# A change to a kernel

A Trainium2 kernel in raw Bass. Each change is traced through the code before it is run; then its result is given, and at the end why.

## The inputs

From the reference program:

~~~python
kernel_name = 'mk_flamingo_gated_d2_seqx_r4_d79ab9'
~~~

The reference program's inputs, by name, type and shape:

~~~text
x: float32 [16, 256, 256]
ctx_1024: float32 [16, 77, 256]
mask_Bx1xSxS2_if1: int32 [16, 1, 256, 77]
mask_1x1xSxS2_ik0: int32 [1, 1, 256, 77]
g_xattn: float32 [2]
g_ffn: float32 [2]
L0_xattn_Wq: float32 [256, 256]
L0_xattn_Wk: float32 [256, 256]
L0_xattn_Wv: float32 [256, 256]
L0_xattn_Wo: float32 [256, 256]
L0_xattn_bo: float32 [256]
L0_ffn_gate_w: float32 [8, 256]
L0_ffn_gate_up_w: float32 [8, 2048, 256]
L0_ffn_down_w: float32 [8, 256, 1024]
L1_xattn_wq_w: float32 [256, 256]
L1_xattn_wq_b: float32 [256]
L1_xattn_wk_w: float32 [256, 256]
L1_xattn_wk_b: float32 [256]
L1_xattn_wv_w: float32 [256, 256]
L1_xattn_wv_b: float32 [256]
L1_xattn_wo_w: float32 [256, 256]
L1_xattn_wo_b: float32 [256]
L1_ffn_w_freq_real: float32 [256, 256]
L1_ffn_w_freq_imag: float32 [256, 256]
L1_ffn_bias: float32 [256]
~~~

## The kernel

This version passes the check below. Parts that the changes do not touch are left out, as marked.

~~~python
from contextlib import ExitStack
import numpy as np
import concourse.bass as bass
from concourse import mybir
F32 = mybir.dt.float32
F16 = mybir.dt.float16
BF16 = mybir.dt.bfloat16
I32 = mybir.dt.int32
U32 = mybir.dt.uint32
ALU = mybir.AluOpType
ACT = mybir.ActivationFunctionType
AX = mybir.AxisListType.X
P = 128
NB, S, D = 16, 256, 256
S2 = 77
H, DH = 16, 16
KC = D // P
QT = S // P
HC = H // KC
E, F = 8, 1024
FC = F // P
TILES = 2 * NB + E
CAP = NB * S + S
SCALE = 64.0
INV = 1.0 / SCALE
BIG = 2.0 ** 100
EPS = 1e-5
ROOT = 0.25
# ... lines 29 to 34 left out
C_ID, C_UT, C_ONE, C_SEL, C_IOTA, C_BASE, C_MH = 0, 128, 256, 384, 392, 400, 408
C_END = C_MH + H * S2
# ... lines 37 to 42 left out
        self.layer, self._half = layer, half
# ... lines 44 to 46 left out
def at(layer, i):
    return Batch(layer, i, i // 2, i % 2)
# ... lines 49 to 60 left out
class Chain:
    def __init__(self, eng, sem, per, i, wait=None):
        self.eng, self.sem, self.per, self.i, self.k = eng, sem, per, i, 0
        self.wait = wait or type(eng).wait_ge
    def link(self, ins):
        self.k += 1
        assert self.k <= self.per, self.sem
        ins.then_inc(self.sem, 1)
        self.wait(self.eng, self.sem, self.i * self.per + self.k)
    def end(self):
        assert self.k == self.per, (self.k, self.per)
def build(nc, a, out):
# ... lines 73 to 76 left out
    x1_d = nc.dram_tensor("x1_scratch", (NB * S, D), F32, kind="Internal").ap()
    xs_d = nc.dram_tensor("expert_in", (E * CAP, D), F32, kind="Internal").ap()
    ys_d = nc.dram_tensor("expert_out", (TILES * S, D), F32, kind="Internal").ap()
    def rows(dram, start):
        return dram[bass.ds(start, S), :].rearrange("(p t) d -> p t d", t=QT)
# ... lines 82 to 84 left out
    with ExitStack() as ctx:
        def sb(name, shape, dt):
            return ctx.enter_context(nc.sbuf_tensor(name, shape, dt))
        def sem(name):
            return ctx.enter_context(nc.semaphore(name))
# ... lines 90 to 93 left out
        cst = sb("cst", [P, C_END], F32)
# ... lines 95 to 104 left out
        we_flat = sb("we", [P, 2, 3 * 2 * 2048], F16)
        we = we_flat[:].rearrange("p b (k i n) -> p b k i n", k=3, i=2)
# ... lines 107 to 178 left out
        shift = sb("shift", [P, E], F32)
        slotx = sb("slotx", [P, NB * QT * 2], F32)
        slott = sb("slott", [P, NB * QT * 2], F32)
        slotz = sb("slotz", [P, NB * QT * 2], F32)
        tbl = sb("tbl", [1, 2 * E + 1], I32)
        zeros = sb("zeros", [P, QT, D], F32)
        wes = sb("wes", [P, 1, 2048], F32)
# ... lines 186 to 209 left out
        s.root = sem("root")
# ... lines 211 to 229 left out
        s.maxima = sem("maxima")
# ... lines 231 to 233 left out
        s.weights = sem("weights")
# ... lines 235 to 274 left out
        s.root_after_step = sem("root_after_step")
        s.combine_step = sem("combine_step")
        s.places_recalled = sem("places_recalled")
        s.padding_zeroed = sem("padding_zeroed")
        s.tiles_counted = sem("tiles_counted")
# ... lines 280 to 285 stand in the diff
        s.tile_high = sem("tile_high")
        s.tile_low = sem("tile_low")
        s.gate_up = sem("gate_up")
        s.gelu = sem("gelu")
        s.product = sem("product")
# ... lines 291 to 295 left out
        s.count_step = sem("count_step")
        used = []
        def wait_apart(eng, which, value):
            eng.wait_ge(which, value)
            if not isinstance(value, int):
# ... lines 301 to 304 left out
                else:
                    eng.tensor_tensor(cell[0:1, n:n + 1], cell[0:1, 1:2], cell[0:1, 1:2], ALU.add)
# ... lines 307 to 317 left out
        def weights_low(eng, b, g):
            if eng is nc.gpsimd:
                wait_apart(eng, s.weights, b.n * GP + g + 1)
            else:
                eng.wait_ge(s.weights, b.n * GP + g + 1)
            eng.tensor_tensor(pr[0:S2, g % 4, 1], pr32[0:S2, g % 2], pr[0:S2, g % 4, 0],
                              ALU.subtract).then_inc(low_done(b, g)[0], 1)
        block = ctx.enter_context(nc.Block())
        @block.sync
        def _(sp):
            def load(b):
                src = (x_d, x1_d)[b.layer]
                sp.dma_start(xin[:, b.par], rows(src, b.i * S)).then_inc(s_xin[b.par], 16)
                msk = rows(m0_d, b.i * S) if b.layer == 0 else rows(m1_d, 0)
                sp.dma_start(mraw[:, b.par], msk).then_inc(s_xin[b.par], 16)
            load(at(0, 0))
            sp.dma_start(cst[:], a["consts"]).then_inc(s.consts_in, 16)
# ... lines 335 to 353 left out
            def step0(b, front, tail, pre, ld):
# ... lines 355 to 358 left out
            def keep(b):
                sp.wait_ge(s.row_update, b.n + 1)
                sp.dma_start(rows(x1_d, b.i * S), x1[:, b.par]).then_inc(s_x1st[b.par], 16)
            free_and_load(at(0, 2))
            sp.wait_ge(s.pool_setup, 8)
            for k in range(5):
                n = TILES * S // P // 5
                dst = ys_d.rearrange("(k p t) d -> k p t d", k=5, p=P)[k]
                sp.dma_start(dst, zeros[:, 0:1].to_broadcast([P, n, D])).then_inc(s.table_zeroed, 16)
            steps(sp, 0, step0)
            keep(at(0, 15))
            for k in range(2):
                sp.wait_ge(s_x1st[k], 16 * (NB // 2))
            sp.wait_ge(s.tiles_counted, 1)
            for k in range(2):
                sp.wait_ge(s_scat[k], 64 * (NB // 2))
            sp.wait_ge(s.padding_zeroed, 16 * E)
            with sp.Fori(0, E) as e:
                t0 = sp.value_load(tbl[0:1, bass.ds(e, 1)], min_val=0, max_val=TILES)
                t1 = sp.value_load(tbl[0:1, bass.ds(e + 1, 1)], min_val=1, max_val=TILES)
                with sp.Fori(t0, t1) as g:
                    sp.wait_ge(s.tile_turned, g + 1)
                    row = tile_row(e, g, t0)
                    sp.dma_start(xs, rows(xs_d, row)).then_inc(s.tile_in, 16)
            tend = sp.value_load(tbl[0:1, E:E + 1], min_val=1, max_val=TILES)
            sp.wait_ge(s.tile_turned, tend + 1)
            sp.dma_start(xs, rows(xs_d, 0)).then_inc(s.tile_in, 16)
            def step1(b, front, tail, pre, ld):
# ... lines 387 to 390 left out
            def store(b):
                sp.wait_ge(s.final_rows, b.i + 1)
                sp.dma_start(rows(out_d, b.i * S), ob[:, b.par]).then_inc(s_ost[b.par], 16)
            for i in range(3):
                free_and_load(at(1, i))
            steps(sp, 1, step1)
            store(at(1, 15))
            for k in range(2):
                sp.wait_ge(s_ost[k], 16 * (NB // 2))
# ... lines 400 to 406 stand in the diff
                pool.tensor_tensor(we[:, par, part, 1], stage, we[:, par, part, 0],
                                   ALU.subtract).then_inc(s.expert_weights, 1)
            def fetch(expert, part):
                if part < 2:
                    src = a["guT"][bass.ds(expert * D + part * P, P), :]
                else:
                    src = a["dnT"][bass.ds(expert * F, F), :].rearrange("(c p) n -> p c n", p=P)
                dst = wes[:, 0] if part < 2 else wes[:, 0].rearrange("p (c n) -> p c n", c=FC)
                pool.dma_start(dst, src).then_inc(s.expert_weights_in, 16)
            def ln_root(kind, count, done, b):
                ch = Chain(pool, (s.root_step, s.root_after_step)[kind], 1, b.n)
                wait_apart(pool, done, b.n + 1)
                ch.link(pool.tensor_scalar(ve[:, kind], mv[:, kind, :, 1], EPS, 1.0, ALU.add, ALU.mult))
                pool.tensor_tensor(rstd[:, kind], ve[:, kind], mhalf[:], ALU.pow).then_inc(count, 1)
            def base(b):
# ... lines 422 to 424 left out
                if not (isinstance(b.n, int) and b.n < 2):
                    pool.wait_ge(s.row_update, b.n - 1)
                pool.tensor_tensor(xb[:, b.par], xin[:, b.par],
                                   bias[:, b.layer].unsqueeze(1).to_broadcast([P, QT, D]),
                                   ALU.add).then_inc(s.residual_base, 1)
# ... lines 430 to 432 left out
            def root(b):
                ln_root(0, s.root, s.variance, b)
            def kdiag(b, k):
                if k == 0:
                    wait_apart(pool, s.keys_out, b.n + 1)
                    if not (isinstance(b.n, int) and b.n < 1):
                        wait_apart(pool, s.keys_diagonal, 2 * b.n)
                    pool.tensor_copy(kp[:, 0], kf[:]).then_inc(s.keys_split, 1)
                else:
                    pool.wait_ge(s.keys_split, 2 * b.n + 1)
                    pool.tensor_tensor(kp[:, 1], kf[:], kp[:, 0], ALU.subtract).then_inc(s.keys_split, 1)
                pool.wait_ge(s.keys_split, 2 * b.n + (k + 1))
                if k == 0 and not (isinstance(b.n, int) and b.n < 2):
                    pool.wait_ge(s.scores, GP * (b.n - 1))
                for c in range(KC):
                    ins = pool.tensor_tensor(
                        kbd[:, b.par, k, c],
                        kp[:, k, c].unsqueeze(1).to_broadcast([P, HC, S2]),
                        cst[:, C_SEL:C_SEL + HC].unsqueeze(2).to_broadcast([P, HC, S2]), ALU.mult)
                ins.then_inc(s.keys_diagonal, 1)
            def scatter(b, t):
                if t == 0:
                    wait_apart(pool, s.placed, b.i + 1)
                for k in range(2):
                    pool.indirect_dma_start(
                        out=xs_d, out_offset=bass.IndirectOffsetOnAxis(
                            ap=slot[:, b.par, 2 * t + k:2 * t + k + 1], axis=0),
                        in_=h2[:, b.par, t], in_offset=None).then_inc(s_scat[b.par], 16)
            def gather(b):
                wait_apart(pool, s.places_recalled, b.i + 1)
                for t in range(QT):
                    for k in range(2):
                        pool.indirect_dma_start(
                            out=yg[:, b.par, t, k], out_offset=None, in_=ys_d,
                            in_offset=bass.IndirectOffsetOnAxis(
                                ap=slot[:, b.par, 2 * t + k:2 * t + k + 1], axis=0)).then_inc(s_gat[b.par], 16)
            def residual3(b):
                pool.wait_ge(s.row_update, b.n + 1)
                if not (isinstance(b.i, int) and b.i < 2):
                    pool.wait_ge(s.final_rows, b.i - 1)
                pool.tensor_tensor(x3b[:, b.par], x1[:, b.par],
                                   bias[:, 2].unsqueeze(1).to_broadcast([P, QT, D]),
                                   ALU.add).then_inc(s.final_base, 1)
            def step(b, front, tail, pre, ld):
# ... lines 477 to 482 stand in the diff
                if ld and b.layer == 1:
                    gather(b.after(3))
                if tail:
                    ln_root(1, s.root_after, s.variance_after, pv)
                if tail and b.layer == 1:
                    residual3(pv)
                if late:
                    scatter(b.after(-2), 1)
                if pre:
                    root(b.after(2))
                w_low(b, 5)
                w_low(b, 6)
# ... lines 495 to 506 stand in the diff
            pool.memset(bm[:], 0.0).then_inc(s.pool_setup, 1)
            pool.memset(nfT[:], 0.0).then_inc(s.pool_setup, 1)
            pool.memset(bqz[:], 0.0).then_inc(s.pool_setup, 1)
            pool.memset(vaug[:, :, 0], 1.0).then_inc(s.pool_setup, 1)
            pool.memset(vaug[:, :, 1], 0.0).then_inc(s.pool_setup, 1)
            pool.wait_ge(s.pool_setup, 8)
            pool.wait_ge(s.consts_in, 16)
            pool.wait_ge(s.dve_setup, 3)
            root(at(0, 0))
            kdiag(at(0, 0), 0)
            kdiag(at(0, 0), 1)
# ... lines 518 to 534 stand in the diff
                    pool.wait_ge(s.expert_weights, chunk)
                    if not first and part == 0:
                        gone = pool.value_load(tbl[0:1, bass.ds(e - 1, 1)], min_val=1, max_val=TILES)
                        pool.wait_ge(s.down, gone * FC + FC)
                    fetch(e, part)
                    wait_apart(pool, s.expert_weights_in, (chunk + 1) * 16)
                    weights(chunk, part, par)
            expert(1, 1, True)
            with pool.Fori(1, E // 2) as pair:
                expert(pair * 2, 0)
                expert(pair * 2 + 1, 1)
# ... lines 546 to 554 stand in the diff
            root(at(1, 1))
            steps(pool, 1, step)
            ln_root(1, s.root_after, s.variance_after, at(1, 15))
            residual3(at(1, 15))
        @block.scalar
        def _(act):
            def h_hi(b):
                act.wait_ge(s.normed_turned, b.n + 1)
                act.activation(hT[:, 0], b_t[:].rearrange("p (c n) -> p c n", c=KC),
                               ACT.Copy).then_inc(s.normed_high, 1)
            def h_norm(b):
                act.wait_ge(s.query_scale, b.n + 1)
                if not (isinstance(b.n, int) and b.n < 1):
                    act.wait_ge(s.normed_turned, b.n)
                for t in range(QT):
                    ins = act.activation(h[:, t], xin[:, b.par, t], ACT.Identity,
                                         bias=nq[:, t:t + 1], scale=rq[:, t:t + 1])
                ins.then_inc(s.normed, 1)
            def h2_norm(b):
                act.wait_ge(s.after_shift, b.n + 1)
                if b.layer == 0:
                    if not (isinstance(b.i, int) and b.i < 2):
                        act.wait_ge(s_scat[b.par], b.own * 64)
                else:
                    if not (isinstance(b.i, int) and b.i < 2):
                        act.wait_ge(s.normed_after_turned, b.n - 1)
                for t in range(QT):
                    ins = act.activation(h2[:, b.par, t], x1[:, b.par, t], ACT.Identity,
                                         bias=nr[:, t:t + 1], scale=rstd[:, 1, t:t + 1])
                ins.then_inc(s.normed_after, 1)
            def q_hi(b):
                act.wait_ge(s.queries, b.n + 1)
                if not (isinstance(b.n, int) and b.n < 2):
                    act.wait_ge(s.scores, GP * (b.n - 1))
                act.activation(qT[:, b.par, 0], b_proj[:].rearrange("p (c n) -> p c n", c=KC),
                               ACT.Copy, scale=INV).then_inc(s.queries_high, 1)
            def k_out(b):
                act.wait_ge(s.keys_values, b.n + 1)
                if not (isinstance(b.n, int) and b.n < 1):
                    act.wait_ge(s.keys_split, 2 * b.n)
                for c in range(KC):
                    ins = act.activation(kf[:, c], b_small[:, c * S2:(c + 1) * S2], ACT.Identity,
                                         bias=bkq[:, c:c + 1] if b.layer else 0.0, scale=INV)
                ins.then_inc(s.keys_out, 1)
            def m_out(b):
                act.wait_ge(s.mask_turned, b.n + 1)
                act.activation(mrhs[:], b_top[0:MK, 384:512].bitcast(BF16), ACT.Copy).then_inc(s.mask_ready, 1)
            def expo(b, g):
                act.wait_ge(s.scores, b.n * GP + g + 1)
                if not (isinstance(b.n, int) and b.n * GP + g < 2):
                    act.wait_ge(*(low_done(b, g - 2) if g >= 2 else low_done(b.after(-1), g - 2 + GP)))
                if not (isinstance(b.n, int) and b.n * GP + g < 4):
                    act.wait_ge(s.weighted_values, b.n * GP + (g - 3))
                act.activation(pr32[0:S2, g % 2], b_s[g % 2][0:S2, :], ACT.Exp, scale=ROOT)
                act.activation(pr[0:S2, g % 4, 0], b_s[g % 2][0:S2, :], ACT.Exp,
                               scale=ROOT).then_inc(s.weights, 1)
            def v_hi(b):
                act.wait_ge(s.values_out, b.n + 1)
                if not (isinstance(b.n, int) and b.n < 2):
                    act.wait_ge(s.weighted_values, GP * (b.n - 1))
                act.activation(vaug[0:S2, b.par, 0, :, 0:DH], v32[0:S2], ACT.Copy).then_inc(s.values_high, 1)
            def tail_out(b):
                act.wait_ge(s.normed_after_turned, b.n + 1)
                src = b_t[:].rearrange("p (c n) -> p c n", c=KC)
                dst = h2T[:] if b.layer == 0 else h2s[:, 0]
                act.activation(dst, src, ACT.Copy).then_inc(s.normed_after_high, 1)
            def a_hi(b):
# ... lines 622 to 627 stand in the diff
                if tail:
                    a_hi(pv)
                expo(b, 1)
                if front:
                    v_hi(nx)
                expo(b, 2)
                if front:
                    h_hi(nx)
                expo(b, 3)
                expo(b, 4)
                if front:
                    q_hi(nx)
# ... lines 640 to 643 left out
                    tail_out(pv)
                expo(b, 6)
                expo(b, 7)
                if pre:
                    h_norm(b.after(2))
                if front:
# ... lines 650 to 655 stand in the diff
                if k == 0:
                    act.wait_ge(s.attention_weights_in, 16 * NW)
                act.activation(wat[:, k, 0].rearrange("p c n -> p (c n)"), wst[:, k], ACT.Copy,
                               scale=SCALE).then_inc(s.act_setup, 1)
            act.wait_ge(s.context_in, 16)
            act.activation(ctxs[:, 0], ctx32, ACT.Copy).then_inc(s.act_setup, 1)
            act.wait_ge(s.pool_setup, 6)
            act.activation(bqz[0:1, 0], bqrow[0:1, :], ACT.Copy, scale=SCALE).then_inc(s.act_setup, 1)
            for k in range(2):
                act.wait_ge(s.fourier_product, k + 1)
                act.activation(afT[:, k], b_f[k][:].rearrange("p (c n) -> p c n", c=KC),
                               ACT.Copy).then_inc(s.fourier_read, 1)
            act.wait_ge(s.fourier_product, 3)
            act.activation(mf[:, 0], b_f[2][:].rearrange("p (c n) -> p c n", c=KC), ACT.Copy,
                           scale=SCALE / D).then_inc(s.fourier_read, 1)
            h_norm(at(0, 0))
            h_hi(at(0, 0))
            k_out(at(0, 0))
            v_hi(at(0, 0))
            q_hi(at(0, 0))
            k_out(at(0, 1))
            h_norm(at(0, 1))
            m_out(at(0, 0))
            steps(act, 0, step)
# ... lines 680 to 688 stand in the diff
                               ACT.Copy).then_inc(s.tile_high, 1)
            act.wait_ge(s.credits_given, 1)
            act.wait_ge(s.table_zeroed, 16 * 5)
            x_hi(0)
            with act.Fori(0, E) as e:
                t0 = act.value_load(tbl[0:1, bass.ds(e, 1)], min_val=0, max_val=TILES)
                t1 = act.value_load(tbl[0:1, bass.ds(e + 1, 1)], min_val=1, max_val=TILES)
                with act.Fori(t0, t1) as g:
                    for fc in range(FC):
                        act.wait_ge(s.gate_up, g * FC + (fc + 1))
                        act.wait_ge(s.product, g * FC + (fc + 7))
                        act.activation(ge[:, fc % 2], bank[1 + fc % 3][:, 0:S], ACT.Gelu,
                                       scale=INV).then_inc(s.gelu, 1)
                    x_hi(g + 1)
                    act.wait_ge(s.down, g * FC + 2 * FC)
                    act.wait_ge(s.expert_rows_stored, g * 16 + 16)
                    for t in range(QT):
                        act.activation(ysb[:, t], bank[4 + t][:, 0:D], ACT.Copy,
# ... lines 707 to 717 stand in the diff
            h_norm(at(1, 1))
            m_out(at(1, 0))
            steps(act, 1, step)
            a_hi(at(1, 15))
            h2_norm(at(1, 15))
            tail_out(at(1, 15))
        @block.vector
        def _(dve):
            def stats(kind, src, sem_done, b, par):
                ch = Chain(dve, (s.stats_step, s.stats_after_step)[kind], 1, b.n, wait_apart)
                dve.bn_stats(st[:, kind, 0], src[:, par, 0])
                ch.link(dve.bn_stats(st[:, kind, 1], src[:, par, 1]))
                dve.bn_aggr(mv[:, kind, 0], st[:, kind, 0])
                dve.bn_aggr(mv[:, kind, 1], st[:, kind, 1]).then_inc(sem_done, 1)
            def pre_stats(b):
                dve.wait_ge(s_xin[b.par], 32 * (b.half + 1))
                if b.layer == 1:
                    dve.wait_ge(s_gat[b.par], b.own * 64 + 64)
                    dve.tensor_copy(wcur[:, b.par], wtok[:, bass.ds(b.i, 1)].rearrange(
                        "p o t k -> p (o t k)")).then_inc(s.combine_step, 1)
                    dve.wait_ge(s.combine_step, b.i * 3 + 1)
                    for k in range(2):
                        for t in range(QT):
                            ins = dve.scalar_tensor_tensor(
                                xin[:, b.par, t], yg[:, b.par, t, k],
                                wcur[:, b.par, 2 * t + k:2 * t + k + 1], xin[:, b.par, t],
                                ALU.mult, ALU.add)
# ... lines 745 to 747 left out
                if b.layer == 1:
                    dve.tensor_copy(zeros[:, 0, 0:1], wcur[:, b.par, 0:1]).then_inc(s.experts_added, 1)
            def mask_flags(b):
                ch = Chain(dve, s.mask_step, 3, b.n)
                ch.link(dve.tensor_scalar(eqf[:], mraw[:, b.par], 0, None, ALU.is_equal))
                ch.link(dve.tensor_reduce(full[:], eqf[:], AX, ALU.min))
                dve.tensor_scalar(nbig[:], full[:], BIG, -BIG, ALU.mult, ALU.add)
                ch.link(dve.tensor_scalar(nf[:], full[:], -1.0, 1.0, ALU.mult, ALU.add))
            def mask_rows(b, first=False):
                if not first:
                    dve.wait_ge(s.mask_turned, b.n)
                dve.tensor_tensor(bm[:, :, 0:S2], eqf[:],
                                  nbig[:].unsqueeze(2).to_broadcast([P, QT, S2]), ALU.mult)
            def pre_norm(b, first=False):
                ch = Chain(dve, s.norm_step, 1, b.n)
                dve.wait_ge(s.root, b.n + 1)
                if not first:
                    dve.wait_ge(s.normed, b.n)
                ch.link(dve.tensor_tensor(rq[:], rstd[:, 0], nf[:], ALU.mult))
                dve.scalar_tensor_tensor(nq[:], mv[:, 0, :, 0], -1.0, rq[:],
                                         ALU.mult, ALU.mult).then_inc(s.query_scale, 1)
            def low(dst, hi, src, done, hi_done, n, scale):
                dve.wait_ge(hi_done, n + 1)
                dve.scalar_tensor_tensor(dst, src[:].rearrange("p (c n) -> p c n", c=KC), scale, hi,
                                         ALU.mult, ALU.subtract).then_inc(done, 1)
            def v_out(b):
                dve.wait_ge(s.keys_out, b.n + 1)
                if not (isinstance(b.n, int) and b.n < 1):
                    dve.wait_ge(s.values_low, b.n)
                dst = v32[0:S2]
                src = b_small[0:S2, 160:416].rearrange("p (h d) -> p h d", h=H)
                if b.layer == 0:
                    dve.tensor_scalar(dst, src, INV, None, ALU.mult).then_inc(s.values_out, 1)
                else:
                    dve.scalar_tensor_tensor(dst, src, INV,
                                             bias[0:S2, 3].rearrange("p (h d) -> p h d", h=H),
                                             ALU.mult, ALU.add).then_inc(s.values_out, 1)
            def v_low(b):
                dve.wait_ge(s.values_high, b.n + 1)
                dve.tensor_tensor(vaug[0:S2, b.par, 1, :, 0:DH], v32[0:S2], vaug[0:S2, b.par, 0, :, 0:DH],
                                  ALU.subtract).then_inc(s.values_low, 1)
# ... lines 789 to 791 left out
            def maxima(b, g):
                dve.wait_ge(s.top_scores, b.n * GP + g + 1)
                t, q = g // 4, g % 4
                dve.tensor_reduce(bm[:, t, MROW + 4 * q:MROW + 4 * q + 4],
                                  a_place(g).rearrange("p (h k) -> p h k", h=4),
                                  AX, ALU.max).then_inc(s.maxima, 1)
            def normalise(b):
                dve.wait_ge(s.weighted_values, GP * (b.n + 1))
                if not (isinstance(b.n, int) and b.n < 1):
                    dve.wait_ge(s.attended_turned, b.n)
                ch = Chain(dve, s.attended_step, 1, b.n)
# ... lines 803 to 805 left out
                for t in range(QT):
                    ins = dve.tensor_tensor(att[:, t].rearrange("p (h d) -> p h d", h=H), o[t][:, :, 0:DH],
                                            rden[:, t].unsqueeze(2).to_broadcast([P, H, DH]), ALU.mult)
                ins.then_inc(s.attended, 1)
            def residual(b):
# ... lines 811 to 815 left out
                elif not (isinstance(b.i, int) and b.i < 2):
                    dve.wait_ge(s.final_base, b.i - 1)
                gate = tgs[:, b.layer:b.layer + 1]
                dve.scalar_tensor_tensor(x1[:, b.par], b_proj[:].rearrange("p (t n) -> p t n", t=QT), gate,
                                         xb[:, b.par], ALU.mult, ALU.add).then_inc(s.row_update, 1)
                dve.wait_ge(s.row_update, b.n + 1)
                stats(1, x1, s.variance_after, b, b.par)
            def renorm(b):
                dve.wait_ge(s.root_after, b.n + 1)
                dve.scalar_tensor_tensor(nr[:], mv[:, 1, :, 0], -1.0, rstd[:, 1],
                                         ALU.mult, ALU.mult).then_inc(s.after_shift, 1)
            def route(b):
                ch = Chain(dve, s.route_step, 5, b.i, wait_apart)
                dve.wait_ge(s.logits, b.i + 1)
                ch.link(dve.tensor_copy(lg[:], b_proj[:, 0:QT * E].rearrange("p (t e) -> p t e", t=QT)))
                dve.max(top[:, 0], lg[:, 0])
                ch.link(dve.max(top[:, 1], lg[:, 1]))
                dve.max_index(topi[:, 0], top[:, 0], lg[:, 0])
                ch.link(dve.max_index(topi[:, 1], top[:, 1], lg[:, 1]))
                dve.tensor_tensor(gap[:, bass.ds(b.i, 1)].rearrange("p o t -> p (o t)"),
                                  top[:, :, 1], top[:, :, 0], ALU.subtract)
                ch.link(dve.tensor_copy(topf[:], topi[:]))
                for k in range(2):
                    ins = dve.tensor_tensor(oh[:, :, k],
                                            cst[:, C_IOTA:C_IOTA + E].unsqueeze(1).to_broadcast([P, QT, E]),
                                            topf[:, :, k:k + 1].to_broadcast([P, QT, E]), ALU.is_equal)
                ch.link(ins)
                dve.tensor_tensor(pick[:], oh[:, :, 0], oh[:, :, 1], ALU.add).then_inc(s.picked, 1)
                ch.end()
            def place(b):
                ch = Chain(dve, s.place_step, 4, b.i)
                dve.wait_ge(s.prefix, b.i + 1)
                ch.link(dve.tensor_tensor(rank[:], b_proj[:, 16:32].rearrange("p (t e) -> p t e", t=QT),
                                          carry[:].unsqueeze(1).to_broadcast([P, QT, E]), ALU.add))
                dve.tensor_tensor(carry[:], carry[:], b_proj[:, 32:40], ALU.add)
                for k in range(2):
                    ins = dve.tensor_tensor(sel2[:, :, k], oh[:, :, k], rank[:], ALU.mult)
                ch.link(ins)
                ch.link(dve.tensor_reduce(slotf[:], sel2[:], AX, ALU.add))
                if not (isinstance(b.i, int) and b.i < 2):
                    dve.wait_ge(s_scat[b.par], b.own * 64)
                ch.link(dve.tensor_copy(slot[:, b.par], slotf[:].rearrange("p t k -> p (t k)")))
                dve.tensor_copy(slots[:, bass.ds(b.i, 1)].rearrange("p o k -> p (o k)"),
                                slot[:, b.par]).then_inc(s.placed, 1)
                ch.end()
            def recall(b):
                if not (isinstance(b.i, int) and b.i < 2):
                    dve.wait_ge(s_gat[b.par], b.own * 64)
                dve.tensor_copy(slot[:, b.par],
                                slots[:, bass.ds(b.i, 1)].rearrange("p o k -> p (o k)")).then_inc(s.places_recalled, 1)
            def finish(b):
                dve.wait_ge(s.fourier_out, b.i + 1)
                dve.wait_ge(s.final_base, b.i + 1)
                if not (isinstance(b.i, int) and b.i < 2):
                    dve.wait_ge(s_ost[b.par], b.own * 16)
                dve.scalar_tensor_tensor(ob[:, b.par], b_proj[:].rearrange("p (t n) -> p t n", t=QT),
                                         tgs[:, 3:4], x3b[:, b.par], ALU.mult, ALU.add).then_inc(s.final_rows, 1)
# ... lines 873 to 880 left out
            def step(b, front, tail, pre, ld):
                nx, pv = b.after(1), b.after(-1)
# ... lines 883 to 888 left out
                if front:
                    v_low(nx)
                w_low(b, 2)
                if front:
                    front_low(nx)
                if tail:
                    residual(pv)
                w_low(b, 3)
                w_low(b, 4)
                if tail:
# ... lines 899 to 909 stand in the diff
                if pre and b.layer == 0:
                    mask_flags(b.after(2))
                if front:
                    maxima(nx, 2)
                    maxima(nx, 3)
# ... lines 915 to 920 left out
                if front:
                    maxima(nx, 4)
                    maxima(nx, 5)
                if pre:
                    pre_norm(b.after(2))
                if front:
                    maxima(nx, 6)
                w_low(b, 7)
                if front:
                    maxima(nx, 7)
                normalise(b)
                if tail and b.layer == 0:
                    place(pv)
                if pre:
# ... lines 935 to 940 stand in the diff
            dve.tensor_copy(oneb[:], cst[:, C_ONE:C_ONE + P])
            dve.tensor_copy(carry[:], cst[:, C_BASE:C_BASE + E])
            dve.tensor_copy(mhead[:], cst[0:MK, C_MH:C_END].rearrange("p (h k) -> p h k", h=H)).then_inc(s.consts_in, 1)
            dve.wait_ge(s.act_setup, 1)
            dve.tensor_scalar(tgs[:], tg[:], INV, None, ALU.mult)
            for k, g in ((0, 0), (1, 1), (2, 3)):
                dve.tensor_scalar(bias[:, k], bias[:, k], tg[:, g:g + 1], None, ALU.mult).then_inc(s.dve_setup, 1)
            for k in range(NW):
                dve.wait_ge(s.act_setup, k + 2)
                dve.scalar_tensor_tensor(wat[:, k, 1].rearrange("p c n -> p (c n)"), wst[:, k], SCALE,
                                         wat[:, k, 0].rearrange("p c n -> p (c n)"),
                                         ALU.mult, ALU.subtract).then_inc(s.dve_setup, 1)
            dve.wait_ge(s.act_setup, NW + 2)
            dve.tensor_tensor(ctxs[:, 1], ctx32, ctxs[:, 0], ALU.subtract).then_inc(s.dve_setup, 1)
            dve.wait_ge(s.act_setup, NW + 3)
            dve.scalar_tensor_tensor(bqz[0:1, 1], bqrow[0:1, :], SCALE, bqz[0:1, 0],
                                     ALU.mult, ALU.subtract).then_inc(s.dve_setup, 1)
            dve.wait_ge(s.fourier_read, 3)
            dve.scalar_tensor_tensor(mf[:, 1], b_f[2][:].rearrange("p (c n) -> p c n", c=KC), SCALE / D,
                                     mf[:, 0], ALU.mult, ALU.subtract).then_inc(s.dve_setup, 1)
# ... lines 961 to 971 left out
            for g in range(GP):
                maxima(at(0, 0), g)
            mask_flags(at(0, 1))
            pre_norm(at(0, 1))
            mask_rows(at(0, 1))
            steps(dve, 0, step)
            a_low(at(0, 15))
            residual(at(0, 15))
# ... lines 980 to 986 stand in the diff
            ch.link(dve.tensor_scalar(ntf[:], nti2[:], 1.0, None, ALU.max))
            ch.link(dve.memset(tsf[:], 0.0))
            ch.link(dve.memset(eqf[:, 0, 0:E], 1.0))
            ch.link(dve.tensor_tensor_scan(tsf[:, 1:E + 1], eqf[:, 0, 0:E], ntf[:], 0.0,
                                           ALU.mult, ALU.add))
            ch.link(dve.tensor_copy(tbl[0:1, 0:E + 1], tsf[0:1]))
# ... lines 993 to 1003 stand in the diff
            dve.wait_ge(s.gap_exponential, 2)
            ch.link(dve.tensor_scalar(wone[:], wexp[:], 1.0, None, ALU.add))
            ch.link(dve.reciprocal(wone[:], wone[:]))
            ch.link(dve.tensor_scalar(wtok[:, :, :, 0], wone[:], tg[:, 2:3], None, ALU.mult))
            dve.tensor_tensor(wtok[:, :, :, 1], wtok[:, :, :, 0], wexp[:], ALU.mult).then_inc(s.token_weights, 1)
# ... lines 1009 to 1014 left out
            def x_low(g):
                dve.wait_ge(s.tile_high, g + 1)
                dve.tensor_tensor(xT[:, 1], b_t[:].rearrange("p (c n) -> p c n", c=KC), xT[:, 0],
                                  ALU.subtract).then_inc(s.tile_low, 1)
            dve.wait_ge(s.tiles_counted, 1)
            x_low(0)
            with dve.Fori(0, E) as e:
                t0 = dve.value_load(tbl[0:1, bass.ds(e, 1)], min_val=0, max_val=TILES)
                t1 = dve.value_load(tbl[0:1, bass.ds(e + 1, 1)], min_val=1, max_val=TILES)
                with dve.Fori(t0, t1) as g:
                    for fc in range(FC):
                        dve.wait_ge(s.gelu, g * FC + (fc + 1))
                        dve.scalar_tensor_tensor(a32[:, fc % 2], bank[1 + fc % 3][:, S:2 * S], INV,
                                                 ge[:, fc % 2], ALU.mult, ALU.mult).then_inc(s.product, 1)
                        dve.wait_ge(s.product, g * FC + (fc + 9))
                        dve.wait_ge(s.down, g * FC + (fc + 5))
                        dve.tensor_copy(act16[:, fc % 4, 0], a32[:, fc % 2]).then_inc(s.activation, 1)
                        dve.wait_ge(s.activation, g * (2 * FC) + (2 * fc + 1))
                        dve.tensor_tensor(act16[:, fc % 4, 1], a32[:, fc % 2], act16[:, fc % 4, 0],
                                          ALU.subtract).then_inc(s.activation, 1)
# ... lines 1035 to 1051 left out
            for g in range(GP):
                maxima(at(1, 0), g)
# ... lines 1054 to 1061 left out
        def _(pe):
            def turn(dst, src):
                for c in range(KC):
                    for t in range(QT):
                        last = pe.transpose(dst[:, c * S + t * P:c * S + (t + 1) * P],
                                            src[:, t, c * P:(c + 1) * P], ident)
# ... lines 1068 to 1074 left out
            def proj_q(b):
                pe.wait_ge(s.normed_low, b.n + 1)
                for m in range(KC):
                    n = 0
                    total = 6 + (2 if b.layer else 0)
                    if b.layer:
                        for k in range(2):
                            pe.matmul(b_proj[:, m * S:(m + 1) * S], bqz[:, k, m * P:(m + 1) * P], nfT[:],
# ... lines 1083 to 1091 left out
            def proj_kv(b):
                for m in range(KC):
                    for n, (c, i, j) in enumerate([(c, i, j) for c in range(KC) for i, j in PASSES]):
                        pe.matmul(b_small[:, m * S2:(m + 1) * S2],
                                  wat[:, 4 * b.layer + 1, i, c, m * P:(m + 1) * P],
                                  ctxs[:, j, c, bass.ds(b.i * S2, S2)], start=n == 0, stop=n == 5)
                for n, (c, i, j) in enumerate([(c, i, j) for c in range(KC) for i, j in PASSES]):
                    last = pe.matmul(b_small[0:S2, 160:416], ctxs[:, i, c, bass.ds(b.i * S2, S2)],
                                     wat[:, 4 * b.layer + 2, j, c], start=n == 0, stop=n == 5)
                last.then_inc(s.keys_values, 1)
            def top_scores(b, g):
# ... lines 1103 to 1109 left out
                elif g == 1:
                    pe.wait_ge(s.values_out, b.n + (2 if isinstance(b.i, int) and b.i == 0 else 1))
                else:
                    pe.wait_ge(s.maxima, b.n * GP + (g - 1))
# ... lines 1114 to 1117 left out
            def t_mask(b):
                pe.wait_ge(s.maxima, GP * (b.n + 1))
# ... lines 1120 to 1123 left out
            def scores(b, g):
# ... lines 1125 to 1128 left out
                if g >= 2:
                    pe.wait_ge(s.weights, b.n * GP + (g - 1))
# ... lines 1131 to 1177 left out
            def step(b, front, tail, pre, ld):
                nx, pv = b.after(1), b.after(-1)
# ... lines 1180 to 1206 left out
                if tail:
                    if front:
                        pe.wait_ge(s.normed_low, nx.n + 1)
# ... lines 1210 to 1215 left out
                if tail:
                    pe.wait_ge(s.normed_after_high, pv.n + 1)
                    if front:
                        pe.wait_ge(s.queries_low, nx.n + 1)
# ... lines 1220 to 1224 left out
                if front:
                    top_scores(nx, 4)
                    top_scores(nx, 5)
                scores(b, 7)
                values(b, 5)
                if front:
                    top_scores(nx, 6)
                values(b, 6)
                if front:
                    top_scores(nx, 7)
# ... lines 1235 to 1237 left out
                if front:
                    t_mask(nx)
                if pre:
                    pe.wait_ge(s.maxima, GP * (nx.n + 1))
                    proj_kv(b.after(2))
# ... lines 1243 to 1259 left out
            proj_kv(b0)
            proj_q(b0)
            pe.wait_ge(s.values_out, 1)
            proj_kv(at(0, 1))
# ... lines 1264 to 1269 left out
            pe.wait_ge(s.placed, NB - 1)
            proj_o(last0)
            t_h2(last0)
            pe.wait_ge(s.normed_after_high, NB)
            logits(last0)
            prefix(last0)
            pe.wait_ge(s.tiles_counted, 1)
            pe.wait_ge(s.credits_given, 1)
            def t_x(g):
                pe.wait_ge(s.tile_in, g * 16 + 16)
                turn(b_t, xs).then_inc(s.tile_turned, 1)
            gate_up = we
            def up(par, g, fc):
                pe.wait_ge(s.product, g * FC + ((fc + 6) if fc >= 3 else (7, 8, 6)[fc]))
                for half in range(2):
                    col = half * F + fc * P
                    for n, (c, i, j) in enumerate([(c, i, j) for c in range(KC) for i, j in PASSES]):
                        last = pe.matmul(bank[1 + fc % 3][:, half * S:(half + 1) * S],
# ... lines 1288 to 1290 left out
            def down(par, g, fc):
                if fc == 0:
                    pe.wait_ge(s.expert_rows, g * 2 + 2)
                pe.wait_ge(s.activation, g * (2 * FC) + (2 * fc + 2))
                for t in range(QT):
                    for n, (i, j) in enumerate(PASSES):
                        last = pe.matmul(bank[4 + t][:, 0:D], act16[:, fc % 4, i, t * P:(t + 1) * P],
                                         we[:, par, 2, j, fc * D:(fc + 1) * D],
                                         start=fc == 0 and n == 0, stop=fc == FC - 1 and n == 2)
                last.then_inc(s.down, 1)
            t_x(0)
            with pe.Fori(0, E // 2) as pair:
                for par in range(2):
                    e = pair * 2 + par
                    t0 = pe.value_load(tbl[0:1, bass.ds(e, 1)], min_val=0, max_val=TILES)
                    t1 = pe.value_load(tbl[0:1, bass.ds(e + 1, 1)], min_val=1, max_val=TILES)
                    with pe.Fori(t0, t1) as g:
                        pe.wait_ge(s.expert_weights, e * 3 + 3)
                        pe.wait_ge(s.tile_low, g + 1)
                        up(par, g, 0)
# ... lines 1311 to 1321 stand in the diff
                last = pe.transpose(b_top[0:1, 384 + 64 * t:384 + 64 * (t + 1)].bitcast(BF16),
# ... lines 1323 to 1329 stand in the diff
            for g in range(GP):
                top_scores(b1, g)
            t_mask(b1)
            steps(pe, 1, step)
            last1 = at(1, 15)
            t_att(last1)
            pe.wait_ge(s.final_rows, NB - 1)
            proj_o(last1)
            t_h2(last1)
            pe.wait_ge(s.normed_after_low, NB)
            token_major(h2s, mf, s.fourier_out)
def tables():
    c = np.zeros((P, C_END), np.float32)
# ... lines 1343 to 1348 left out
    c[:, C_BASE:C_BASE + E] = np.arange(E) * CAP
    m = np.zeros((P, H, S2), np.float32)
# ... lines 1351 to 1357 left out
def kernel(**inputs):
# ... lines 1359 to 1362 left out
    laid = {
        "x": arr["x"], "mask0": arr["mask_Bx1xSxS2_if1"], "mask1": arr["mask_1x1xSxS2_ik0"],
        "consts": consts, "dcos": dcos, "dsin": dsin, "dnsin": tables()[2] * np.float32(-1),
        "ctxT": arr["ctx_1024"].transpose(2, 0, 1).reshape(D, NB * S2),
# ... lines 1367 to 1385 left out
    out = nc.dram_tensor("out_0", (NB, S, D), F32, kind="ExternalOutput").ap()
# ... lines 1387 to 1389 left out
~~~

## The check

Each version is built for the chip and then run in the instruction-level simulator with its race detector on. The run must end, and the outputs must be finite and agree with the reference within bounds. A version can fail by a data race, a semaphore race, a deadlock, NaN or inf, wrong values, a read of memory that it has not written, or a refusal by the build. The simulator fills memory that was never written with NaN and refuses most reads of bytes that still belong to an earlier tile.

## Change 1, to the kernel above

~~~diff
--- before.py
+++ after.py
@@ -280,6 +280,7 @@
         s.gap_exponential = sem("gap_exponential")
         s.expert_weights_in = sem("expert_weights_in")
         s.expert_weights = sem("expert_weights")
+        s.first_high = sem("first_high")
         s.split_step = sem("split_step")
         s.tile_turned = sem("tile_turned")
         s.tile_in = sem("tile_in")
@@ -400,7 +401,7 @@
         @block.gpsimd
         def _(pool):
             def weights(chunk, part, par, waited=None):
-                ch = Chain(pool, s.split_step, 2, chunk, wait_apart)
+                ch = Chain(pool, s.split_step, 2, chunk - 3, wait_apart)
                 stage = wes[:, 0]
                 ch.link(pool.tensor_scalar(stage, stage, SCALE, 1.0, ALU.mult, ALU.mult))
                 ch.link(pool.tensor_copy(we[:, par, part, 0], stage))
@@ -477,6 +478,9 @@
                 pv = b.after(-1)
                 if front:
                     kdiag(b.after(1), 0)
+                if b.layer == 0 and isinstance(b.i, int) and b.i in (14, 15):
+                    pool.wait_ge(s.expert_weights, b.i - 13)
+                    fetch(0, b.i - 13)
                 late = b.layer == 0 and not (isinstance(b.i, int) and b.i < 2)
                 if late:
                     scatter(b.after(-2), 0)
@@ -495,12 +499,6 @@
                 if front:
                     kdiag(b.after(1), 1)
                     base(b.after(1))
-                if b.layer == 0 and isinstance(b.i, int) and b.i in (13, 14):
-                    part = b.i - 12
-                    pool.wait_ge(s.expert_weights, part)
-                    fetch(0, part)
-                    pool.wait_ge(s.expert_weights_in, 16 * (part + 1))
-                    weights(part, part, 0)
             pool.memset(cell[0:1, 1:2], 0.0).then_inc(s.pool_setup, 1)
             pool.memset(mhalf[:], -0.5).then_inc(s.pool_setup, 1)
             pool.memset(zeros[:], 0.0).then_inc(s.pool_setup, 1)
@@ -518,17 +516,12 @@
             base(at(0, 0))
             root(at(0, 1))
             fetch(0, 0)
-            pool.wait_ge(s.expert_weights_in, 16)
-            weights(0, 0, 0)
             steps(pool, 0, step)
             ln_root(1, s.root_after, s.variance_after, at(0, 15))
             for i in (14, 15):
                 for t in range(QT):
                     scatter(at(0, i), t)
             pool.wait_ge(s.tiles_counted, 1)
-            with pool.Fori(0, E) as e:
-                end = pool.value_load(tbl[0:1, bass.ds(e + (E + 1), 1)], min_val=0, max_val=E * CAP - S)
-                pool.dma_start(rows(xs_d, end), zeros[:]).then_inc(s.padding_zeroed, 16)
             def expert(e, par, first=False):
                 for part in range(3):
                     chunk = e * 3 + part
@@ -546,9 +539,9 @@
             tend = pool.value_load(tbl[0:1, E:E + 1], min_val=1, max_val=TILES)
             wait_apart(pool, s.expert_rows_stored, (tend + 1) * 16)
             gather(at(1, 0))
+            kdiag(at(1, 0), 0)
+            root(at(1, 0))
             gather(at(1, 1))
-            root(at(1, 0))
-            kdiag(at(1, 0), 0)
             kdiag(at(1, 0), 1)
             base(at(1, 0))
             gather(at(1, 2))
@@ -622,6 +615,9 @@
                 act.wait_ge(s.attended_turned, b.n + 1)
                 act.activation(aT[:, 0], b_t[:].rearrange("p (c n) -> p c n", c=KC),
                                ACT.Copy).then_inc(s.attended_high, 1)
+            def first_expert(part):
+                act.wait_ge(s.expert_weights_in, 16 * (part + 1))
+                act.activation(we[:, 0, part, 0], wes[:, 0], ACT.Copy, scale=SCALE).then_inc(s.first_high, 1)
             def step(b, front, tail, pre, ld):
                 nx, pv = b.after(1), b.after(-1)
                 expo(b, 0)
@@ -650,6 +646,8 @@
                     m_out(nx)
                 if pre:
                     k_out(b.after(2))
+                if b.layer == 0 and isinstance(b.i, int) and b.i >= 13:
+                    first_expert(b.i - 13)
             act.wait_ge(s.small_inputs_in, 16 * 8)
             act.activation(tg[:], gates[:], ACT.Tanh).then_inc(s.act_setup, 1)
             for k in range(NW):
@@ -680,9 +678,12 @@
             a_hi(at(0, 15))
             h2_norm(at(0, 15))
             tail_out(at(0, 15))
+            act.wait_ge(s.tiles_counted, 1)
+            with act.Fori(0, E) as e:
+                end = act.value_load(tbl[0:1, bass.ds(e + (E + 1), 1)], min_val=0, max_val=E * CAP - S)
+                act.dma_start(rows(xs_d, end), zeros[:]).then_inc(s.padding_zeroed, 16)
             act.wait_ge(s.gap_exponential, 1)
             act.activation(wexp[:], gap[:], ACT.Exp).then_inc(s.gap_exponential, 1)
-            act.wait_ge(s.tiles_counted, 1)
             def x_hi(g):
                 act.wait_ge(s.tile_turned, g + 2)
                 act.activation(xT[:, 0], b_t[:].rearrange("p (c n) -> p c n", c=KC),
@@ -707,11 +708,11 @@
                                        scale=INV).then_inc(s.expert_rows, 1)
                     act.wait_ge(s.expert_rows, g * 2 + 4)
                     act.dma_start(rows(ys_d, g * S), ysb).then_inc(s.expert_rows_stored, 16)
+            k_out(at(1, 0))
             h_norm(at(1, 0))
             h_hi(at(1, 0))
             act.wait_ge(s.unmasked_turned, 1)
             act.activation(nfT[0:1, :], b_top[0:1, 384:512].bitcast(BF16), ACT.Copy).then_inc(s.unmasked_ready, 1)
-            k_out(at(1, 0))
             v_hi(at(1, 0))
             q_hi(at(1, 0))
             k_out(at(1, 1))
@@ -899,11 +900,11 @@
                     renorm(pv)
                 if front:
                     q_low(nx)
+                if front:
+                    maxima(nx, 0)
+                    maxima(nx, 1)
                 if pre:
                     pre_stats(b.after(2))
-                if front:
-                    maxima(nx, 0)
-                    maxima(nx, 1)
                 w_low(b, 5)
                 if tail and b.layer == 1:
                     h2_low(pv)
@@ -935,6 +936,11 @@
                     if b.layer == 0:
                         mask_rows(b.after(2))
                     v_out(b.after(2))
+                if b.layer == 0 and isinstance(b.i, int) and b.i >= 13:
+                    part = b.i - 13
+                    dve.wait_ge(s.first_high, part + 1)
+                    dve.scalar_tensor_tensor(we[:, 0, part, 1], wes[:, 0], SCALE, we[:, 0, part, 0],
+                                             ALU.mult, ALU.subtract).then_inc(s.expert_weights, 1)
             dve.wait_ge(s.consts_in, 16)
             dve.tensor_copy(identb[:], ident)
             dve.tensor_copy(utb[:], cst[:, C_UT:C_UT + P])
@@ -980,7 +986,7 @@
             renorm(at(0, 15))
             route(at(0, 15))
             place(at(0, 15))
-            ch = Chain(dve, s.count_step, 13 + 2 * E, 0)
+            ch = Chain(dve, s.count_step, 19, 0)
             ch.link(dve.tensor_tensor(ntf[:], carry[:], cst[:, C_BASE:C_BASE + E], ALU.subtract))
             ch.link(dve.tensor_scalar(nti[:], ntf[:], float(S - 1), None, ALU.add))
             ch.link(dve.tensor_scalar(nti2[:], nti[:], 8, None, ALU.logical_shift_right))
@@ -993,11 +999,15 @@
             dve.tensor_copy(tbl[0:1, E + 1:2 * E + 1], carry[0:1, :]).then_inc(s.tiles_counted, 1)
             ch.link(dve.tensor_scalar(shift[:], ntf[:], float(S), -float(CAP), ALU.mult, ALU.add))
             ch.link(dve.tensor_copy(slotx[:], slots[:].rearrange("p b k -> p (b k)")))
-            for e in range(1, E):
-                src = slotx if e == 1 else slotz
-                ch.link(dve.tensor_scalar(slott[:], slotx[:], float(e * CAP), shift[:, e - 1:e],
-                                          ALU.is_ge, ALU.mult))
-                ch.link(dve.tensor_tensor(slotz[:], src[:], slott[:], ALU.add))
+            n = NB * QT * 2
+            past = h[:].rearrange("p t n -> p (t n)")[:, 0:n * (E - 1)].rearrange("p (n e) -> p n e", n=n)
+            ch.link(dve.tensor_tensor(past, slotx[:].unsqueeze(2).to_broadcast([P, n, E - 1]),
+                                      cst[:, C_BASE + 1:C_BASE + E].unsqueeze(1).to_broadcast([P, n, E - 1]),
+                                      ALU.is_ge))
+            ch.link(dve.tensor_tensor(past, past, shift[:, 0:E - 1].unsqueeze(1).to_broadcast([P, n, E - 1]),
+                                      ALU.mult))
+            ch.link(dve.tensor_reduce(slott[:], past, AX, ALU.add))
+            ch.link(dve.tensor_tensor(slotz[:], slotx[:], slott[:], ALU.add))
             ch.link(dve.tensor_copy(slots[:].rearrange("p b k -> p (b k)"), slotz[:]))
             ch.link(dve.memset(wone[:], 0.0))
             dve.tensor_copy(wone[:, 0, 0:1], gap[:, 0, 0:1]).then_inc(s.gap_exponential, 1)
@@ -1311,11 +1321,13 @@
                         up(par, g, 1)
                         for fc in range(2, FC):
                             up(par, g, fc)
+                            if fc == 2:
+                                t_x(g + 1)
                             down(par, g, fc - 2)
-                        t_x(g + 1)
                         down(par, g, FC - 2)
                         down(par, g, FC - 1)
             b1 = at(1, 0)
+            proj_kv(b1)
             t_h(b1)
             pe.wait_ge(s.unmasked_ready, 1)
             for t in range(QT):
@@ -1323,7 +1335,6 @@
                                     nfb[:, t:t + 1], identb[:])
             last.then_inc(s.unmasked_turned, 1)
             pe.wait_ge(s.unmasked_ready, 2)
-            proj_kv(b1)
             proj_q(b1)
             pe.wait_ge(s.values_out, NB + 1)
             proj_kv(at(1, 1))
~~~

### Trace

1. The diff in order.
 - New semaphore `first_high`. `split_step` chain index becomes `chunk - 3`.
 - Pool: steps 14 and 15 fetch expert 0 parts 1 and 2 into `wes`. The old fetch and split at steps 13 and 14, and the setup split of part 0, go. The eight padding DMAs leave the pool. `kdiag(at(1,0),0)` and `root(at(1,0))` move before `gather(at(1,1))`.
 - Act: `first_expert(part)` ends steps 13 to 15 and writes `we[:,0,part,0]`. Act takes the padding loop. `k_out(at(1,0))` moves before `h_norm`.
 - DVE: `maxima` 0 and 1 before `pre_stats`. Low halves of expert 0 at steps 13 to 15. Count chain length 19. The slot shift is vectorised through `h`.
 - PE: `t_x(g+1)` after `up(…,2)`. `proj_kv(b1)` directly after the expert loops.

2. Expert 0 hand-off. `fetch(0,0)` gives `expert_weights_in` 16. Act, end of step 13, waits 16 and sets `first_high` 1. DVE waits 1 and sets `expert_weights` 1. Pool step 14 waits `b.i - 13` = 1 and fetches part 1 (32). Act waits 32, DVE gives 2, pool step 15 waits 2 and fetches part 2 (48), DVE gives 3. `expert(1,1,True)` waits `chunk` = 3 before overwriting `wes`. Each overwrite of `wes` follows both readers, since DVE's read itself waits on act's.

3. Is there a cycle between pool step 14 and the ends of step 13? Act's end of 13 has `k_out(15)`, which waits `keys_split` 30. That is reached by `kdiag(14,1)` in pool step 13. DVE's `pre_norm(15)` needs `root(15)`, also pool step 13. `place(12)` needs scatters up to batch 10, issued in pool step 12. In step 14 `pre` has no batch 16. No requirement from pool step 14 reaches back to the ends of 13, nor from step 15 to the ends of 14.

4. Are steps 13 to 15 plain integers on act and DVE? The old pool code tested 13 and 14 through the same `steps`. Step 15 has no front, so it is traced apart as well. The body of `steps` is left out. A missing batch would also have broken the old split.

5. Values and legality of the split. Act writes f16 of 64·w; DVE computes 64·w minus it from unscaled `wes`. The old code scaled `wes` in place, with the same result. All operands are SBUF, [P, 2048]. `Chain(…, chunk - 3)`: chunk 3 gives i = 0 and waits 1, 2; chunk 6 gives i = 3 and waits 7, 8. The count is continuous, because chunks 0 to 2 no longer touch `split_step`.

6. Padding on act. `tbl` is read after `tiles_counted` 1. `zeros` was set by a pool memset before `pool_setup` 6, which act waited for. SP waits `padding_zeroed, 16 * E` before any tile load, and the later DVE write to `zeros` follows the gathers, hence those loads. Against scatters of batches 14 and 15 still in flight: `end` is base plus count, so rows [end, end+256) lie past every slot used, and the last one fits CAP = 4352. The pool version did not wait for the scatters either. Per the Trainium skill's DMA page, one queue does not order two DMAs, so disjoint rows are what protected it; they still do.

7. Act `gap_exponential` now follows the padding loop. DVE signals `tiles_counted` before it, so no inversion. The later `tiles_counted` wait is covered by the earlier one.

8. `kdiag(at(1,0),0)` needs `keys_out` 17 from act's first instruction after its expert loop, which needs `keys_values` 17 and `keys_split` 32 (batch 15 done). `root(at(1,0))` needs statistics fed by `gather(at(1,0))`, issued before it. Batch 1's gather comes after, and batch 0's statistics do not use it.

9. `maxima` 0, 1 before `pre_stats`. `q_low(nx)` still precedes them. Could top scores 0 or 1 need the root from `pre_stats`? That root belongs to batch b+2. Pool work behind it is `w_low` 5 and 6, then `kdiag(b.after(1), 1)` and `base(b.after(1))`; PE's `scores(b,7)` and `values(b,5)` come after top scores 4 and 5. `expo(b,6)` needs low 4 only. Some PE lines in between are left out; the printed ones show no dependence.

10. Chain length: old 29 = 14 loop links + 15 others; new 15 + 4 = 19. `past` takes 64·7 = 448 of 512 columns of `h`. The type of `h` is left out; it goes into `b_t` like `xs`, whose f32 high and low split implies f32. `C_BASE+1 … C_BASE+7` hold e·CAP for e = 1..7, and `shift[:, 0:7]` matches `e - 1`. The sum over the last axis equals the old repeated addition, all integers exact in f32. The in-place multiply is linked after the compare.

11. Is `h` free? The transpose of batch 15 feeds `front_low`, which DVE executed long before. The next writer, `h_norm(at(1,0))`, waits `query_scale` 17, produced by DVE after the chain. Ordered both ways.

12. `t_x(g+1)` at fc 2. It waits `tile_in` for tile g+1; SP issues that after `tile_turned` g+2. With the one credit that `x_hi`'s g+2 implies, tile g's turn gives this. `b_t` is free, since PE waited `tile_low` g+1. Can `x_hi(g+1)` now overwrite `xT` while ups 3 to 7 read it? Act calls it after its fc loop, whose last `gate_up` wait is g·8+8. At the last tile, SP's dummy load waits `tend + 1`, met the same way.

13. `proj_kv(b1)` now has no wait after the loops. It writes `b_small`. If that is one of banks 1 to 3, the last `down` waited for the last `activation`, hence the last product and gelu reads. If it were bank 4 or 5, act's `ysb` copy of the last tile would collide. Formerly `t_h` waited for act past its loop. The mapping of `b_small` is left out. The expert phase uses banks 1 to 5 and `b_t`, leaving two others. No printed line places it at 4 or 5.

14. `k_out(at(1,0))` before `h_norm`: `kf` is guarded by `keys_split`, and `bkq` is setup data. `t_h(b1)` still waits behind `h_norm`, and that behind DVE's last `x_low`, so `b_t` is clear.

15. Weighing: no printed line yields a fault. The riskiest new access is `proj_kv(b1)` into `b_small`, which no printed line fully closes; a PSUM race there is the main alternative. Next is the early `tile_turned` against `xT`, closed by `act.wait_ge(s.gate_up, g * FC + (fc + 1))` at fc 7. The forecast is that the version will pass.

Verdict before the run: it passes the check (chance of passing: 77 in 100).

### Result

The version passed the check.

## Why change 1 passed

A near version failed with a data race:

~~~text
RaceCondition: Single-core race (core 0)
READ(tbl) without proper synchronization with prior op WRITE(tbl) which is DVE instruction #1013, but this READ is only synchronized with DVE instructions through #1005.
Prior Instruction I-3989 : DVE TensorCopy wait:S[count_step]>=7 out=[dt.int32@tbl_set:[[17, 1], [1, 9]]] in=[dt.float32@tsf_set:[[9, 1], [1, 9]]]  update:S[count_step]++1
Current Instruction I-791 :  PL TensorLoad out=[R[Pool_tmp_load_tbl_784]] in=[dt.int32@tbl_set:R[Pool_tmp_789][[17, 1], [1, 1]], dt.int32@tbl_set:R[Pool_tpb_base_hi][[17, 1], [1, 1]]] 
~~~

From that version to this one:

~~~diff
--- before.py
+++ after.py
@@ -522,4 +522,5 @@
                 for t in range(QT):
                     scatter(at(0, i), t)
+            pool.wait_ge(s.tiles_counted, 1)
             def expert(e, par, first=False):
                 for part in range(3):
@@ -708,9 +709,9 @@
                     act.wait_ge(s.expert_rows, g * 2 + 4)
                     act.dma_start(rows(ys_d, g * S), ysb).then_inc(s.expert_rows_stored, 16)
+            k_out(at(1, 0))
             h_norm(at(1, 0))
             h_hi(at(1, 0))
             act.wait_ge(s.unmasked_turned, 1)
             act.activation(nfT[0:1, :], b_top[0:1, 384:512].bitcast(BF16), ACT.Copy).then_inc(s.unmasked_ready, 1)
-            k_out(at(1, 0))
             v_hi(at(1, 0))
             q_hi(at(1, 0))
~~~

The easiest place to break was the pool's own read of `tbl`. Change 1 takes the padding loop off the pool but keeps the line above it, `pool.wait_ge(s.tiles_counted, 1)`. The pool still needs it: `expert` reads `gone = pool.value_load(tbl[0:1, bass.ds(e - 1, 1)], ...)`, and `tend` is read later.

The near version lacks that wait, and its message names the pair: pool `TensorLoad` of `tbl` against DVE #1013, a `TensorCopy` from `tsf` waiting `count_step` >= 7. Seven links precede `ch.link(dve.tensor_copy(tbl[0:1, 0:E + 1], tsf[0:1]))`, so that is the eighth. Counting eight back from #1013 gives #1005, likely the copy that ends `place(at(0, 15))` and increments `placed`, which the last scatters wait for. Nothing the pool met later reached the table copy. The register-held index makes the read likely `gone` at the first trip, e = 2; `expert(1, 1, True)` skips it, and the wait on `s.down` comes only after the load.

`tiles_counted` is incremented by the copy into the second part of `tbl`, which follows the linked first copy, so one wait covers both. The rule, from the code and the message: each engine that reads `tbl` must itself be ordered behind that increment. The other hunk between the versions only moves `k_out(at(1, 0))`, and the message does not concern it.

The trace in hindsight. The forecast was right. What decided it was sound for act: step 6 orders act's read of `tbl` behind `tiles_counted`, and step 10's 29 and 19 links recount correctly. The gap is the pool: no step asks what orders `gone` and `tend` once the padding loop has left, so the kept wait is never named.

Steps 4, 10, 11 and 13 rest partly on left-out lines: the body of `steps`, the type of `h`, the `pre_norm` call for batch (1,0), and the bank of `b_small`. The pass shows that the simulator found no conflict in `proj_kv(b1)` or in the earlier `t_x(g + 1)`; it settles nothing about the chip.

To carry over. When a loop that reads a shared table moves to another engine, check that the new engine waits for the table, and also that the old engine keeps its wait for any later read of the same table, here `gone` and `tend`.
